# One-input VectorE reductions between the one-hot batches, extended from the first three double tiles to all of them, with a resized scratch tensor for their unread results

A Trainium2 kernel in raw Bass, reviewed for correctness before it was run.

## The reference

~~~python
import numpy as np
import jax
import jax.numpy as jnp
def _softmax(x, axis=-1):
    return jax.nn.softmax(x, axis=axis)
def _gelu(x):
    return jax.nn.gelu(x, approximate=True)
def _silu(x):
    return jax.nn.silu(x)
def _sigmoid(x):
    return jax.nn.sigmoid(x)
def _layernorm(x, axis=-1, eps=1e-05):
    m = jnp.mean(x, axis=axis, keepdims=True)
    v = jnp.var(x, axis=axis, keepdims=True)
    return (x - m) / jnp.sqrt(v + eps)
def _scatter_add(tgt, idx, src, axis=0):
    return tgt.at[idx].add(src)
def _segment_sum(src, seg, n):
    return jax.ops.segment_sum(src, seg, n)
kernel_name = 'mk_gnn_preln_d1_gnn_r8_1a4c0d'
def setup_inputs(seed: int=0):
    np.random.seed(seed)
    _w = jnp.asarray
    def _rec_inputs():
        import jax
        import jax.numpy as jnp
        _gk = jax.random.key(seed)
        x = -0.0005121 + 1.001 * jax.random.normal(jax.random.fold_in(_gk, 1), (6250, 64), jnp.float32)
        _s = jax.random.randint(jax.random.fold_in(_gk, 2), (100000,), 0, 6250, jnp.int32)
        _d = jax.random.randint(jax.random.fold_in(_gk, 3), (100000,), 0, 6250, jnp.int32)
        _loop = jnp.arange(6250, dtype=jnp.int32)
        src = jnp.concatenate([_s, _d, _loop])
        dst = jnp.concatenate([_d, _s, _loop])
        _o = jnp.argsort(dst, stable=True)
        src = src[_o]
        dst = dst[_o]
        edge_attr_64 = -8.16379e-05 + 0.999858 * jax.random.normal(jax.random.fold_in(_gk, 12), (206250, 64), jnp.float32)
        return (x, src, dst, edge_attr_64)
    x, src, dst, edge_attr_64 = _rec_inputs()
    def _L0_gnn_setup():
        import jax, jax.numpy as jnp
        import numpy as np
        N_NODES = 6250
        N_EDGES = 200000
        HID = 64
        key = jax.random.key(seed)
        ks = jax.random.split(key, 8)
        node_feat = jax.random.normal(ks[0], (N_NODES, HID), dtype=jnp.float32)
        edge_feat = jax.random.normal(ks[1], (N_EDGES, HID), dtype=jnp.float32)
        src = jax.random.randint(ks[2], (N_EDGES,), 0, N_NODES, dtype=jnp.int32)
        dst = jax.random.randint(ks[3], (N_EDGES,), 0, N_NODES, dtype=jnp.int32)
        s1 = 1.0 / np.sqrt(HID)
        s2 = 1.0 / np.sqrt(2 * HID)
        W1 = jax.random.uniform(ks[4], (HID, 2 * HID), jnp.float32, -s1, s1)
        b1 = jax.random.uniform(ks[5], (2 * HID,), jnp.float32, -s1, s1)
        W2 = jax.random.uniform(ks[6], (2 * HID, HID), jnp.float32, -s2, s2)
        b2 = jax.random.uniform(ks[7], (HID,), jnp.float32, -s2, s2)
        return {'node_feat': node_feat, 'edge_feat': edge_feat, 'src': src, 'dst': dst, 'W1': W1, 'b1': b1, 'W2': W2, 'b2': b2}
    _L0_gnn_all = _L0_gnn_setup()
    _L0_gnn_in = {k: v for k, v in _L0_gnn_all.items() if k in ('W1', 'b1', 'W2', 'b2')}
    del _L0_gnn_all
    return {'x': x, 'src': src, 'dst': dst, 'edge_attr_64': edge_attr_64, 'L0_gnn_W1': _L0_gnn_in['W1'], 'L0_gnn_b1': _L0_gnn_in['b1'], 'L0_gnn_W2': _L0_gnn_in['W2'], 'L0_gnn_b2': _L0_gnn_in['b2']}
def reference(x, src, dst, edge_attr_64, L0_gnn_W1, L0_gnn_b1, L0_gnn_W2, L0_gnn_b2):
    import jax
    import jax.numpy as jnp
    def _L0_gnn_ref(node_feat, edge_feat, src, dst, W1, b1, W2, b2):
        import jax, jax.numpy as jnp
        import numpy as np
        N_NODES = 6250
        N_EDGES = 200000
        HID = 64
        msg = node_feat[src] + edge_feat
        agg = jax.ops.segment_sum(msg, dst, num_segments=node_feat.shape[0])
        h = jax.nn.relu(agg @ W1 + b1)
        return h @ W2 + b2
    h = jnp.maximum(_layernorm(x, axis=-1), 0.0)
    x = x + _L0_gnn_ref(h, edge_attr_64, src, dst, L0_gnn_W1, L0_gnn_b1, L0_gnn_W2, L0_gnn_b2)
    return x
_drawn_inputs = setup_inputs
def setup_inputs(seed=0):
    import zlib
    import numpy as np
    out = dict(_drawn_inputs(seed))
    spreads = {}
    factors = {'L0_gnn_b1': 7.07, 'L0_gnn_b2': 3.761}
    for name, (base, spread) in spreads.items():
        noise = np.random.default_rng([zlib.crc32(name.encode()), seed]).standard_normal(out[name].shape)
        drawn = base * np.exp(spread * noise) if base else spread * noise
        out[name] = jnp.asarray(drawn.astype(out[name].dtype))
    for name, factor in factors.items():
        out[name] = (out[name] * factor).astype(out[name].dtype)
    return out
~~~

## The kernel before

This version passed the check below.

Parts that the change does not touch are left out, as marked.

~~~python
import numpy as np
import concourse.bass as bass
from concourse import mybir
from contextlib import ExitStack
def build_gnn_layer(nc, x, src, dst, edge, w1, b1, w2, b2, out):
    f32, i32, bf16, f16 = mybir.dt.float32, mybir.dt.int32, mybir.dt.bfloat16, mybir.dt.float16
    ALU = mybir.AluOpType
    ACT = mybir.ActivationFunctionType
    AX = mybir.AxisListType
    P = 128
    N, F = x.shape
    E = dst.shape[0]
    HID = w1.shape[1]
    EPS = 1e-5
    NT = -(-N // P)
    NLAST = N - (NT - 1) * P
    SLOTS = 64
    LAST = NT // 2
    DTS = LAST + 1
    HALF = 56
    assert NT % 2 == 1 and 2 * HALF >= NLAST and HALF % 8 == 0
    ROWP, STEP = 125, 66
    PER = E // ROWP
    PR = PER // STEP
    ROWS = ROWP * PR
    assert ROWS * STEP == E
    ROWS_16, LAST_16 = 112, 96
    CK, KK, W = 18, 2, 24
    CHUNK = P * KK
    RANGE = CK * CHUNK
    SLOT_EDGES = 4
    PIECE = 3
    PIECES = CK // PIECE
    TILES_E = CK * KK
    BATCH = 26
    ROUNDS, STEPS = 5, 15
    HI = 50
    FAR_NODE = -1.0
    LO_SHIFT, LO_BIT, HI_BITS = 9, 0x80, 0x40000000
    LO_STEP = 1 << LO_SHIFT
    H_SCALE = 8192.0
    assert F - 1 < 8 * 8
    BATCHES = [[26, 26, 26, 25, 25], [19, 19, 18]]
    assert sum(BATCHES[0]) == P and sum(BATCHES[1]) == HALF and max(BATCHES[0]) == BATCH
    def batches_of(j):
        return len(BATCHES[j // LAST])
    def batch_pairs(j, b):
        return BATCHES[j // LAST][b]
    def batch_first(j, b):
        return sum(BATCHES[j // LAST][:b])
    def batch_index(j, b):
        return ROUNDS * j + b
    def steps_of(j):
        return 3 * batches_of(j)
    def step_index(j, u):
        return STEPS * j + u
    def step_pairs(j, u):
        pairs = batch_pairs(j, u // 3)
        cuts = [-(-pairs * k // 3) for k in range(4)]
        return cuts[u % 3], cuts[u % 3 + 1]
    def counted_after(n):
        j = min(n // ROUNDS, LAST)
        return step_index(j, 3 * (n - ROUNDS * j) + 2) + 1
    def tiles_in(j):
        return 2 if j < LAST else 1
    def share(number, first, last, turn):
        if not first <= turn <= last:
            return range(0)
        n, t = last - first + 1, turn - first
        return range(number * t // n, number * (t + 1) // n)
    h_dram = nc.dram_tensor("h_rows", (P * NT, F), f32, kind="Internal").ap()
    comb_dram = nc.dram_tensor("comb_rows", (E + SLOTS, 2), i32, kind="Internal").ap()
    ctx = ExitStack()
    with ctx:
        def sb(name, shape, dt=f32):
            return ctx.enter_context(nc.sbuf_tensor(name, shape, dt))
        def ps(name, shape, dt=f32):
            return ctx.enter_context(nc.psum_tensor(name, shape, dt))
        def sem(name):
            return ctx.enter_context(nc.semaphore(name))
        x_sb = sb("x_sb", [P, NT, F])
        h_sb = sb("h_sb", [P, NT, F])
        h_parts = sb("h_parts", [P, NT, 2, F], f16)
        counts = [sb(f"counts{b}", [P, NT, 2 * P], f16) for b in range(2)]
        arena = [counts[b][:, :, :].rearrange("p s q -> p (s q)").bitcast(bf16) for b in range(2)]
        edges = [sb(f"edges{b}", [P, CK, KK * F]) for b in range(SLOT_EDGES)]
        e_hot = [sb(f"e_hot{b}", [P, TILES_E, W]) for b in range(2)]
        lo_hot = [sb(f"lo_hot{b}", [P, BATCH, P], bf16) for b in range(2)]
        hi_hot = [sb(f"hi_hot{b}", [P, BATCH, HI], bf16) for b in range(2)]
        dst_sb = sb("dst_sb", [ROWP, PER + 1], i32)
        comb_sb = arena[0][0:ROWP, 0:4 * PER]
        src_sb = lo_hot[1][:, :, :].rearrange("p i w -> p (i w)")[0:ROWP, 0:2 * PER].bitcast(i32)
        a_eq = arena[0][0:ROWP, 4 * PER:4 * PER + PR * HI]
        assert 4 * PER + PR * HI <= NT * 2 * P and 2 * PER <= BATCH * P
        sq_sb = arena[1][:, 0:2 * NT * F].bitcast(f32).rearrange("p (t f) -> p t f", f=F)
        l_hot = arena[1][0:ROWP, 2 * NT * F:2 * NT * F + PR * P]
        a_lt = arena[1][0:ROWP, 2 * NT * F + PR * P:2 * NT * F + PR * (P + HI)]
        assert 2 * NT * F + PR * (P + HI) <= NT * 2 * P
        agg = arena[0].bitcast(f32)
        comb_words = comb_sb.bitcast(i32).rearrange("p (e q) -> p e q", q=2)[:, :, 0]
        lo_words = e_hot[0][:, :, :].rearrange("p i w -> p (i w)")[:, 0:P].bitcast(i32)
        comb_nodes = comb_sb.bitcast(f32).rearrange("p (e q) -> p e q", q=2)[:, :, 1]
        out_of_order = h_sb[0:ROWP, :, :].rearrange("p t f -> p (t f)")[:, 0:PER]
        first_a = sb("first_a", [ROWP, PR], i32)
        first_b = sb("first_b", [ROWP, PR], i32)
        first_af = sb("first_af", [ROWP, PR, 2], bf16)
        first_bf = sb("first_bf", [ROWP, PR, 2], bf16)
        row_i = sb("row_i", [P, NT], i32)
        row_base = sb("row_base", [P, NT])
        rp_f = sb("rp_f", [P, NT + 1])
        cnt = [sb(f"cnt{b}", [P, 2]) for b in range(2)]
        node_f = sb("node_f", [P, NT + 1])
        g2 = [sb(f"g2_{b}", [P, 2, STEP], i32) for b in range(2)]
        below = [sb(f"below{b}", [P, 2, STEP], bf16) for b in range(2)]
        ell_idx = [sb(f"ell_idx{b}", [P, 2], i32) for b in range(2)]
        ell = [sb(f"ell{b}", [P, 2, SLOTS, 2], i32) for b in range(2)]
        hi_m = [sb(f"hi_m{b}", [P, 2 * SLOTS], bf16) for b in range(2)]
        codes = [sb(f"codes{b}", [P, 2, P, 2], bf16) for b in range(2)]
        r0_f = sb("r0_f", [1, NT])
        r0_i = sb("r0_i", [1, NT], i32)
        dst_rows = [sb(f"dst_rows{b}", [2 * CK, CHUNK], i32) for b in range(2)]
        rel_rows = [sb(f"rel_rows{b}", [2 * CK, CHUNK]) for b in range(2)]
        tile_base = sb("tile_base", [2 * CK, 1])
        rel_sb = [sb(f"rel_sb{b}", [P, 2, CK, KK]) for b in range(2)]
        pad_sb = sb("pad_sb", [SLOTS, 2])
        low_row = sb("low_row", [P, 2, CK])
        win_tab = sb("win_tab", [P, 2, CK, W])
        iota_lo = sb("iota_lo", [P, P], bf16)
        iota_hi = sb("iota_hi", [P, HI], bf16)
        lo_table = sb("lo_table", [P, P], bf16)
        hi_table = sb("hi_table", [P, HI], bf16)
        iota_w = sb("iota_w", [P, W])
        iota_p = sb("iota_p", [P, 1])
        low_raw = sb("low_raw", [P, 20])
        ones = sb("ones", [P, 2 * P])
        ones_b = sb("ones_b", [P, P], bf16)
        wide = sb("wide", [P, 2 * P])
        ident = wide[:, P - 1:2 * P - 1]
        next_a, next_b = wide[:, P:2 * P], wide[:, 0:P]
        ident_b = sb("ident_b", [P, P], bf16)
        unread = sb("unread", [P, 3 * ROUNDS])
        mean = sb("mean", [P, NT])
        shift = sb("shift", [P, NT])
        var = sb("var", [P, NT])
        std = sb("std", [P, NT])
        rstd = sb("rstd", [P, NT])
        eps_col = sb("eps_col", [P, 1])
        w1_sb = sb("w1_sb", [2 * F, HID])
        w2_sb = sb("w2_sb", [HID, F])
        b1_col = sb("b1_col", [HID, 1])
        b2_all = sb("b2_all", [P, F])
        agg_sb = sb("agg_sb", [P, 2 * P])
        hid_sb = sb("hid_sb", [P, 2 * P])
        o_sb = [sb(f"o_sb{b}", [P, 2, F]) for b in range(2)]
        far_w = sb("far_w", [P, 6])
        far_t = sb("far_t", [P, 6])
        far_d = sb("far_d", [P, 3, NT])
        far_c = sb("far_c", [P, 2, 2, CK])
        worst = sb("worst", [P, 1])
        flag_f = sb("flag_f", [1, 1])
        flag_i = sb("flag_i", [1, 1], i32)
        g_dst = sb("g_dst", [P, 1], i32)
        g_src = sb("g_src", [P, 1], i32)
        g_rel = sb("g_rel", [P, 1])
        g_far = sb("g_far", [P, 1])
        g_hot = e_hot[0][:, :, :].rearrange("p i w -> p (i w)")[:, 0:P]
        g_msg = e_hot[1][:, :, :].rearrange("p i w -> p (i w)")[:, 0:2 * F].rearrange("p (m f) -> p m f", m=2)
        count_ps = [ps(f"count_ps{b}", [P, 2, 512]) for b in range(3)]
        sum_ps = [ps(f"sum_ps{b}", [P, 512]) for b in range(2)]
        def hid_ps(f):
            return sum_ps[f % 2][:, 0:2 * P]
        def out_ps(f):
            return sum_ps[f % 2][:, 2 * P:2 * P + 2 * F]
        def codes_ps(j):
            return sum_ps[(j + 1) % 2][:, 3 * P:4 * P].bitcast(bf16)
        def rel_ps(j):
            return sum_ps[j % 2][:, 0:KK * 2 * CK]
        row_ps = sum_ps[0][:, 0:NT]
        shift_ps = sum_ps[LAST % 2][:, 260:261]
        next_ps = sum_ps[LAST % 2][:, 264:264 + NT]
        base_ps = sum_ps[LAST % 2][:, 320:320 + NT]
        worst_ps = sum_ps[(LAST + 1) % 2][:, 3 * P:4 * P]
        SLICES = 4
        CUTS = [NT * s // SLICES for s in range(SLICES + 1)]
        ACT_SLICES = 2
        dst_in, next_in, w_in = sem("dst_in"), sem("next_in"), sem("w_in")
        src_in = sem("src_in")
        x_zero = sem("x_zero")
        x_in = [sem(f"x_in{s}") for s in range(SLICES)]
        const_made, pool_step, dve_step = sem("const_made"), sem("pool_step"), sem("dve_step")
        comb_made, comb_out = sem("comb_made"), sem("comb_out")
        first_made, rows_found, rows_made_idx = sem("first_made"), sem("rows_found"), sem("rows_made_idx")
        mean_made, mean_sub, squared, var_made, std_made, scale_made = (
            sem("mean_made"), sem("mean_sub"), sem("squared"), sem("var_made"), sem("std_made"), sem("scale_made"))
        h_made, h_scaled, h_out, part_made = (
            sem("h_made"), sem("h_scaled"), sem("h_out"), sem("part_made"))
        rest_in_parts = sem("rest_in_parts")
        bias_added = sem("bias_added")
        rows_in = [sem("rows_in0"), sem("rows_in1")]
        below_made, cnt_made, rp_made = sem("below_made"), sem("cnt_made"), sem("rp_made")
        shifted, shift_made = sem("shifted"), sem("shift_made")
        idx_made, r0_set, r0_made = sem("idx_made"), sem("r0_set"), sem("r0_made")
        ell_in = [sem("ell_in0"), sem("ell_in1")]
        matched, turned, codes_made = sem("matched"), sem("turned"), sem("codes_made")
        hots_made, counted, copied = sem("hots_made"), sem("counted"), sem("copied")
        dst_rows_in = [sem("dst_rows_in0"), sem("dst_rows_in1")]
        rel_made, rel_turned, rel_copied, e_hots = sem("rel_made"), sem("rel_turned"), sem("rel_copied"), sem("e_hots")
        edges_in = [sem(f"edges_in{b}") for b in range(SLOT_EDGES)]
        edges_done, sums_done = sem("edges_done"), sem("sums_done")
        agg_copied, hid_made, relu_made = sem("agg_copied"), sem("hid_made"), sem("relu_made")
        rows_made, rows_added = sem("rows_made"), sem("rows_added")
        rows_out = [sem("rows_out0"), sem("rows_out1")]
        far_found, far_read, worst_made, worst_turned, flag_made = (
            sem("far_found"), sem("far_read"), sem("worst_made"), sem("worst_turned"), sem("flag_made"))
        def bc(ap, shape):
            return ap.to_broadcast(shape)
        with nc.Block() as block:
            def x_slice_dmas(s):
                return (CUTS[s] < NT - 1) + 2 * (CUTS[s + 1] == NT)
            row_groups = [slice(0, ROWS_16), slice(ROWS_16, ROWP)]
            last_groups = [slice(0, LAST_16), slice(LAST_16, NLAST)]
            def edge_rows(ap):
                return ap[0:E].rearrange("(p e) -> p e", p=ROWP)
            @block.sync
            def _(sp):
                for rows in row_groups:
                    sp.dma_start(dst_sb[rows, 0:PER], edge_rows(dst)[rows, :]).then_inc(dst_in, 16)
                for rows in row_groups:
                    sp.dma_start(src_sb[rows, :], edge_rows(src)[rows, :]).then_inc(src_in, 16)
                for s in range(SLICES):
                    lo, hi = CUTS[s], CUTS[s + 1]
                    full = min(hi, NT - 1)
                    sp.dma_start(x_sb[:, lo:full, :],
                                 x[lo * P:full * P, :].rearrange("(t p) f -> p t f", p=P)).then_inc(x_in[s], 16)
                    if hi == NT:
                        sp.wait_ge(x_zero, 1)
                        for rows in last_groups:
                            sp.dma_start(x_sb[rows, NT - 1, :], x[(NT - 1) * P:N, :][rows, :]).then_inc(x_in[s], 16)
                def load_edges(j, h, first):
                    t = 2 * j + h
                    if t >= SLOT_EDGES:
                        sp.wait_ge(edges_done, t - SLOT_EDGES + 1)
                    for q in range(PIECES):
                        if j >= 2:
                            spread = step_index(j, q) if h == 1 else step_index(j - 1, STEPS - PIECES + q)
                            sp.wait_ge(counted, spread + 1)
                        c = q * PIECE
# ... lines 248 to 254 left out
                def store_rows(f):
                    sp.wait_ge(rows_added, f + 1)
                    if f < LAST:
                        sp.dma_start(out[2 * f * P:(2 * f + 2) * P, :].rearrange("(h p) f -> p h f", p=P),
                                     o_sb[f % 2][:, :, :]).then_inc(rows_out[f % 2], 16)
                    else:
                        for rows in last_groups:
                            sp.dma_start(out[2 * f * P:N, :][rows, :], o_sb[f % 2][rows, 0, :]
# ... lines 263 to 269 left out
                for j in range(DTS):
                    if j < LAST:
                        sp.wait_ge(r0_made, j + 1)
                        _, firsts = nc.values_load_multi_w_load_instructions(
                            r0_i[0:1, 2 * j:2 * j + 2], engines=[mybir.EngineType.SP], min_val=0, max_val=E - RANGE,
                            skip_runtime_bounds_check_because="held to the last range of edges")
                    else:
                        firsts = [E - RANGE]
                    if j >= 2:
# ... lines 279 to 301 left out
            def _(act):
# ... lines 303 to 334 left out
                def take_codes(j):
                    act.wait_ge(turned, j + 1)
                    if j >= 2:
                        act.wait_ge(hots_made, batch_index(j - 1, 0))
                    nc.scalar.copy(codes[j % 2][:, :, :, :],
                                   bc(codes_ps(j).rearrange("p (c i o) -> p c i o", c=2, o=1), [P, 2, P, 2])
# ... lines 341 to 348 left out
                def copy_agg(f):
                    act.wait_ge(sums_done, f + 1)
                    act.wait_ge(edges_done, min(2 * f + 2, NT))
                    if f >= 1:
                        act.wait_ge(hid_made, f)
                    cols = 2 * P if f < LAST else 2 * HALF
                    nc.scalar.copy(agg_sb[:, 0:cols], sum_ps[f % 2][:, 0:cols]).then_inc(agg_copied, 1)
                def relu(f):
                    act.wait_ge(hid_made, f + 1)
                    act.wait_ge(w_in, 80)
                    if f >= 1:
                        act.wait_ge(rows_made, f)
                    cols = 2 * P if f < LAST else 2 * HALF
                    nc.scalar.activation(hid_sb[:, 0:cols], hid_ps(f)[:, 0:cols], ACT.Relu,
                                         bias=b1_col[:, 0:1]).then_inc(relu_made, 1)
                def copy_counts(j, u):
                    g = step_index(j, u)
                    act.wait_ge(counted, g + 1)
                    half = P if j < LAST else HALF
                    a, b = step_pairs(j, u)
                    first = batch_first(j, u // 3)
# ... lines 370 to 376 left out
                for j in range(DTS + 1):
# ... lines 378 to 380 left out
                    if j == 0:
                        act.wait_ge(comb_out, 48)
                        act.wait_ge(rows_found, 1)
                    for u in range(steps_of(j) if j < DTS else 0):
                        copy_counts(j, u)
                        if u == 2 and f >= 0:
                            relu(f)
                        if j == 0 and u == 2:
                            take_part()
                        if u == 8:
                            take_rel(j)
                        if u == 8 and j + 1 < DTS:
                            take_codes(j + 1)
                relu(DTS - 2)
# ... lines 395 to 397 left out
            def _(pool):
# ... lines 399 to 456 left out
                def gather_slots(j):
# ... lines 458 to 462 left out
                    for h in range(2):
                        rows = HALF if j == LAST and h == 1 else P
                        nc.gpsimd.indirect_dma_start(
                            out=ell[j % 2][0:rows, h, :, :].rearrange("p s w -> p (s w)"), out_offset=None,
# ... lines 467 to 507 left out
            def _(dve):
# ... lines 509 to 593 left out
                        dve.wait_ge(turned, j - 1)
                    words = ell[j % 2][:, :, :, :].rearrange("p h s w -> p (h s w)")
                    nodes, his = words.bitcast(f32)[:, 1::2], words.bitcast(bf16)[:, 1::4]
                    for h in range(2):
                        at = slice(h * SLOTS, (h + 1) * SLOTS)
                        col = 2 * j + h
                        last = nc.vector.scalar_tensor_tensor(out=hi_m[j % 2][:, at], in0=nodes[:, at],
                                                              scalar=node_f[:, col:col + 1], in1=his[:, at],
                                                              op0=ALU.not_equal, op1=ALU.add)
                    last.then_inc(matched, 1)
                def hots(j, b):
                    n = batch_index(j, b)
                    pairs = batch_pairs(j, b)
                    first = batch_first(j, b)
                    dve.wait_ge(codes_made, j + 1)
                    if n >= 2:
                        dve.wait_ge(counted, counted_after(n - 2))
                    def one(out_ap, table_ap, which, width):
                        return nc.vector.tensor_tensor(
                            out_ap.rearrange("p i (a t) -> p i a t", t=2),
                            bc(table_ap.rearrange("p (o a t) -> p o a t", o=1, t=2), [P, pairs, width // 2, 2]),
                            bc(codes[j % 2][:, which, first:first + pairs, :].rearrange("p i (o t) -> p i o t", o=1),
                               [P, pairs, width // 2, 2]), ALU.is_equal)
                    one(lo_hot[n % 2][:, 0:pairs, :], lo_table[:, :], 0, P)
                    one(hi_hot[n % 2][:, 0:pairs, :], hi_table[:, :], 1, HI).then_inc(hots_made, 1)
                def one_input(n):
                    nc.vector.tensor_reduce(unread[:, n:n + 1], iota_w[:, :], AX.X, ALU.max)
                def edge_hots(m, h):
                    dve.wait_ge(rel_copied, m + 1)
                    t = 2 * m + h
                    if m >= 1:
                        dve.wait_ge(edges_done, t - 1)
                    nc.vector.tensor_tensor(
                        e_hot[h][:, :, :].rearrange("p (c k) w -> p c k w", k=KK),
                        bc(win_tab[:, m // LAST, :, :].rearrange("p c (o w) -> p c o w", o=1), [P, CK, KK, W]),
                        bc(rel_sb[m % 2][:, h, :, :].rearrange("p c (k o) -> p c k o", o=1), [P, CK, KK, W]),
                        ALU.is_equal).then_inc(e_hots, 1)
                def add_rows(f):
                    n = tiles_in(f)
                    dve.wait_ge(rows_made, f + 1)
                    dve.wait_ge(bias_added, f + 1)
                    if f >= 2:
                        dve.wait_ge(rows_out[f % 2], 16 * (f // 2))
                    nc.vector.tensor_tensor(o_sb[f % 2][:, 0:n, :],
                                            out_ps(f)[:, 0:n * F].rearrange("p (h f) -> p h f", f=F),
                                            x_sb[:, 2 * f:2 * f + n, :], ALU.add).then_inc(rows_added, 1)
                def limits():
                    nc.vector.memset(far_t[:, 0:1], float(SLOTS))
                    nc.vector.memset(far_t[:, 5:6], 0.0)
                    for v in range(2):
                        nc.vector.tensor_scalar(far_c[:, v, 0, :], low_row[:, v, :], float(W - 1), iota_p[:, 0:1],
                                                ALU.add, ALU.is_lt)
                        last = nc.vector.tensor_scalar(far_c[:, v, 1, :], low_row[:, v, :], iota_p[:, 0:1], None, ALU.is_le)
                    chain(last)
                    chain(nc.vector.tensor_reduce(far_t[:, 1:5], far_c[:, :, :, :], AX.X, ALU.add))
                    nc.vector.tensor_scalar(far_t[:, 1:5:2], far_t[:, 1:5:2], -float(CHUNK), None, ALU.mult)
                    chain(nc.vector.tensor_scalar(far_t[:, 2:5:2], far_t[:, 2:5:2], float(CHUNK), None, ALU.mult))
                def how_far():
                    dve.wait_ge(far_found, 1)
                    nc.vector.tensor_tensor(far_d[:, 0, :], next_ps, rp_f[:, 0:NT], ALU.subtract)
                    chain(nc.vector.tensor_tensor(far_d[:, 1, :], base_ps, rp_f[:, 0:NT], ALU.subtract))
                    dve.sem_inc(far_read, 1)
                    dve.wait_ge(h_out, 16)
                    dve.wait_ge(next_in, 32)
                    nc.vector.memset(far_w[:, :], 0.0)
                    chain(nc.vector.tensor_tensor(out_of_order, dst_sb[:, 0:PER], dst_sb[:, 1:PER + 1], ALU.is_gt))
                    nc.vector.tensor_reduce(far_w[0:ROWP, 5:6], out_of_order, AX.X, ALU.max)
                    chain(nc.vector.tensor_tensor(far_d[:, 2, :], far_d[:, 0, :], far_d[:, 1, :], ALU.subtract))
                    nc.vector.tensor_reduce(far_w[:, 0:1], far_d[:, 0, :], AX.X, ALU.max)
                    nc.vector.tensor_reduce(far_w[:, 1:3], far_d[:, 1:3, 0:NT - 1], AX.X, ALU.max)
                    chain(nc.vector.tensor_copy(far_w[:, 3:5], far_d[:, 1:3, NT - 1]))
                    chain(nc.vector.tensor_tensor(far_w[:, :], far_w[:, :], far_t[:, :], ALU.subtract))
                    nc.vector.tensor_reduce(worst[:, :], far_w[:, :], AX.X, ALU.max).then_inc(worst_made, 1)
                def make_flag():
                    dve.wait_ge(worst_turned, 1)
                    chain(nc.vector.tensor_reduce(flag_f[:, :], worst_ps[0:1, :], AX.X, ALU.max))
                    chain(nc.vector.tensor_scalar(flag_f[:, :], flag_f[:, :], 0.0, 1.0, ALU.max, ALU.min))
                    nc.vector.tensor_copy(flag_i[:, :], flag_f[:, :]).then_inc(flag_made, 1)
                nc.vector.memset(x_sb[:, NT - 1, :], 0.0).then_inc(x_zero, 1)
                nc.vector.memset(eps_col[:, :], EPS)
                find_rows()
                pack_src()
                take_rows()
                for s in range(ACT_SLICES):
                    find_mean(s).then_inc(mean_made, 1)
                for s in range(ACT_SLICES, SLICES - 1):
                    subtract_mean(s)
                count_below(0)
                set_pointers(0)
                subtract_mean(SLICES - 1)
                for s in range(SLICES):
                    variance(s)
                count_below(1)
                set_pointers(1)
                match(0)
                normalize()
                dve.wait_ge(const_made, 3)
                for j in range(DTS):
                    for b in range(batches_of(j)):
                        hots(j, b)
                        if j < 3 and b in ((1, 3, 4), (0, 2, 3), (0, 2, 3))[j]:
                            one_input(batch_index(j, b))
                        if j == 0 and b == 2:
                            rest_of_h()
                        if b == 0 and j >= 1:
                            edge_hots(j - 1, 0)
                        if b == 1 and j >= 1:
                            edge_hots(j - 1, 1)
                        if b == 2 and j + 1 < DTS:
                            match(j + 1)
                        if b == min(3, batches_of(j) - 1) and j >= 2:
                            add_rows(j - 2)
                        if b == 4 and j == LAST - 2:
                            dve.wait_ge(shifted, 1)
                            nc.vector.tensor_copy(ell_idx[LAST % 2][0:HALF, 1:2], shift_ps[0:HALF, :]).then_inc(shift_made, 1)
                        if b == (1 if j + 2 < LAST else 0) and j + 2 < DTS:
                            count_below(j + 2)
                        if b == (2 if j + 2 < LAST else 1) and j + 2 < DTS:
                            set_pointers(j + 2)
                edge_hots(DTS - 1, 0)
                limits()
                how_far()
                add_rows(DTS - 2)
                make_flag()
                add_rows(DTS - 1)
            @block.tensor
            def _(pe):
                pe.wait_ge(first_made, 1)
                for k in range(PR):
                    nc.tensor.matmul(row_ps, l_hot[:, k * P:(k + 1) * P], a_eq[:, k * HI:k * HI + NT],
                                     start=(k == 0), stop=False, skip_group_check=True)
                for k in range(PR):
                    last = nc.tensor.matmul(row_ps, ones_b[0:ROWP, :], a_lt[:, k * HI:k * HI + NT],
                                            start=False, stop=(k == PR - 1), skip_group_check=True)
                last.then_inc(rows_found, 1)
                pe.wait_ge(const_made, 2)
                def turn_codes(j):
                    pe.wait_ge(matched, j + 1)
                    if j >= 1:
                        pe.wait_ge(codes_made, j)
                    if j >= 3:
                        pe.wait_ge(rows_added, j - 2)
                    los = ell[j % 2][:, :, :, :].rearrange("p h s w -> p (h s w)").bitcast(bf16)[:, 0::4]
                    nc.tensor.transpose(codes_ps(j)[:, 0:P], los, ident_b[:, :])
                    nc.tensor.transpose(codes_ps(j)[:, P:2 * P], hi_m[j % 2][:, :], ident_b[:, :]).then_inc(turned, 1)
                def turn_rel(j):
                    n = tiles_in(j) * CK
                    pe.wait_ge(rel_made, j + 1)
                    if j >= 1:
                        pe.wait_ge(rel_copied, j)
                    if j >= 2:
                        pe.wait_ge(rows_added, j - 1)
                    for k in range(KK):
                        last = nc.tensor.transpose(rel_ps(j)[:, k * 2 * CK:k * 2 * CK + n],
                                                   rel_rows[j % 2][0:n, k:CHUNK:KK], ident[0:n, 0:n])
                    last.then_inc(rel_turned, 1)
                def count(j, u):
                    g = step_index(j, u)
                    n = batch_index(j, u // 3)
                    if u % 3 == 0:
                        pe.wait_ge(hots_made, n + 1)
                    if g >= 3:
                        pe.wait_ge(copied, g - 2)
                    a, b = step_pairs(j, u)
                    for i in range(b - a):
                        for h in range(2):
                            rows = slice(h * SLOTS, (h + 1) * SLOTS)
                            last = nc.tensor.matmul(count_ps[u % 3][:, h, i * NT:(i + 1) * NT],
                                                    lo_hot[n % 2][rows, a + i, :], hi_hot[n % 2][rows, a + i, 0:NT],
                                                    start=True, stop=True)
                    last.then_inc(counted, 1)
                def sum_cols(m):
                    return 2 * P if m < LAST else 2 * HALF
                parts = h_parts[:, :, :, :].rearrange("p s a f -> p s (a f)")
                def node_sums(m, his):
                    cols = sum_cols(m)
                    last = None
                    for s in his:
                        last = nc.tensor.matmul(sum_ps[m % 2][:, 0:cols], parts[:, s, :],
                                                counts[m % 2][:, s, 0:cols], start=(s == 0), stop=False,
                                                skip_group_check=True)
                    return last
                def edge_sums(m, h, tiles):
                    t = 2 * m + h
                    for i in tiles:
                        c, k = i // KK, i % KK
                        if i == 0:
                            pe.wait_ge(edges_in[t % SLOT_EDGES], 16 * PIECES * (t // SLOT_EDGES + 1))
                            pe.wait_ge(e_hots, t + 1)
                        low = h * P + lows[m // LAST][c]
                        half = slice(k * F, (k + 1) * F)
                        last = nc.tensor.matmul(sum_ps[m % 2][half, low:low + W],
                                                edges[t % SLOT_EDGES][:, c, k * F:(k + 1) * F], e_hot[h][:, i, :],
                                                start=False, stop=False, skip_group_check=True)
                        if i == TILES_E - 1:
                            last.then_inc(edges_done, 1)
                raw = [31 * (c // 4) + 8 * (c % 4) - 8 for c in range(CK)]
                lows = [[min(max(r, 0), P - W) for r in raw],
                        [min(max(r + NLAST - (31 * 4 + 16), 0), P - W) for r in raw]]
                def hidden(f):
                    cols = 2 * P if f < LAST else 2 * HALF
                    pe.wait_ge(agg_copied, f + 1)
                    if f >= 1:
# ... lines 797 to 799 left out
                def rows(f):
                    pe.wait_ge(relu_made, f + 1)
                    for h in range(tiles_in(f)):
                        n = P if f < LAST else NLAST
                        last = nc.tensor.matmul(out_ps(f)[0:n, h * F:(h + 1) * F], hid_sb[:, h * P:h * P + n], w2_sb[:, :],
                                                start=True, stop=True)
                    last.then_inc(rows_made, 1)
                NODES = [0, 17, 17, 33, 33, 49]
                assert NODES[-1] == NT
                turn_codes(0)
                for j in range(DTS + 1):
                    m, f = j - 1, j - 2
                    for v in range(ROUNDS):
                        for u in range(3 * v, 3 * v + 3):
                            if j < DTS and u < steps_of(j):
                                count(j, u)
                        if f >= 0 and v == 0:
                            if f == 0:
                                pe.wait_ge(w_in, 80)
                            hidden(f)
                        if f >= 0 and v == 1:
                            rows(f)
                        if m >= 0:
# ... lines 823 to 835 left out
                            last = node_sums(m, range(NODES[v], NODES[v + 1]))
                            if v % 2 == 1 and v // 2 < tiles_in(m):
                                edge_sums(m, v // 2, range(TILES_E))
                            if v == ROUNDS - 1:
                                last.then_inc(sums_done, 1)
                        if v == 2 and j + 1 < DTS:
                            turn_codes(j + 1)
                        if v == 2 and j < DTS:
                            turn_rel(j)
                        if j == LAST - 2 and v == 3:
                            pe.wait_ge(rp_made, DTS)
                            pe.wait_ge(codes_made, LAST)
                            pe.wait_ge(rel_copied, LAST - 1)
                            nc.tensor.matmul(shift_ps[0:P - HALF, :], ident[:, HALF:P], rp_f[:, NT - 1:NT],
                                             start=True, stop=True).then_inc(shifted, 1)
                        if j == LAST and v == 3:
                            pe.wait_ge(r0_set, LAST)
                            pe.wait_ge(rel_copied, DTS)
                            nc.tensor.matmul(next_ps, next_a, rp_f[:, 0:NT], start=True, stop=False)
                            nc.tensor.matmul(next_ps, next_b, rp_f[:, 1:NT + 1], start=False, stop=True)
                            nc.tensor.matmul(base_ps, ones[0:1, 0:P], r0_f[0:1, :], start=True, stop=True
                                             ).then_inc(far_found, 1)
                        if j == DTS and v == 2:
                            pe.wait_ge(worst_made, 1)
                            pe.wait_ge(rows_added, DTS - 1)
# ... lines 861 to 869 left out
        G_TILES = E // P
        G_TWICE = (G_TILES + 1) * P - E
        def col(ap, lo):
            return ap[bass.ds(lo, P)].rearrange("(p o) -> p o", o=1)
        def rows_in_tile(t):
            return P if t < NT - 1 else NLAST
        with nc.If(anew):
            with nc.Block() as block:
# ... lines 878 to 988 left out
def kernel(**inputs):
# ... lines 990 to 994 left out
    for name in names:
        a = np.ascontiguousarray(inputs[name])
        arrays[f"in_{name}"] = a
        args.append(nc.dram_tensor(f"in_{name}", a.shape, mybir.dt.from_np(a.dtype), kind="ExternalInput").ap())
    args.append(nc.dram_tensor("out_0", inputs["x"].shape, mybir.dt.float32, kind="ExternalOutput").ap())
# ... lines 1000 to 1002 left out
~~~

## The change

The VectorE loop builds one-hot tables with `tensor_tensor` comparisons that take two SBUF inputs, and between some batches it issues a small `tensor_reduce` with one input whose result nobody uses. These short one-input instructions break up the run of two-input ones, so that work sharing the second SBUF read interface, such as GpSimd's, can get in. The change issues them in every double tile rather than only the first three. The scratch tensor `unread` is resized to one column per double tile, indexed by `j`.

~~~diff
--- before.py
+++ after.py
@@ -137,9 +137,9 @@
         wide = sb("wide", [P, 2 * P])
         ident = wide[:, P - 1:2 * P - 1]
         next_a, next_b = wide[:, P:2 * P], wide[:, 0:P]
         ident_b = sb("ident_b", [P, P], bf16)
-        unread = sb("unread", [P, 3 * ROUNDS])
+        unread = sb("unread", [P, DTS])
         mean = sb("mean", [P, NT])
         shift = sb("shift", [P, NT])
         var = sb("var", [P, NT])
         std = sb("std", [P, NT])
@@ -690,10 +690,10 @@
                 dve.wait_ge(const_made, 3)
                 for j in range(DTS):
                     for b in range(batches_of(j)):
                         hots(j, b)
-                        if j < 3 and b in ((1, 3, 4), (0, 2, 3), (0, 2, 3))[j]:
-                            one_input(batch_index(j, b))
+                        if b in ((1, 3, 4) if j == 0 else (0, 2, 3)):
+                            one_input(j)
                         if j == 0 and b == 2:
                             rest_of_h()
                         if b == 0 and j >= 1:
                             edge_hots(j - 1, 0)
~~~

## The check

The check is the build for the chip, then a run in the instruction-level simulator with its race detector on. The run must end, and the outputs must be finite and agree with the reference within bounds. The ways it can end:

A. it passes
B. a data race: two accesses to the same memory (SBUF, PSUM or DRAM) that nothing orders, a PSUM bank conflict among them
C. a semaphore race: a wait that different increments can meet, or an increment or clear that is not ordered with a wait and can change what the wait sees
D. deadlock or hang: instructions wait on each other for ever, whether the build finds the cycle, the simulator stops, or the run times out
E. NaN or inf turns up in an output or on the way
F. wrong values: finite, but they differ from the reference by more than the check allows
G. a read of memory that was never written or still holds another tile's data, or an access out of bounds
H. the build refuses the kernel: no space, an operand or instruction that the hardware rules do not allow, or a check of the builder such as low-precision accumulation
I. the chip stops the program with an error

## The review, before the run

**Sizes.** N = 6250 gives NT = 49, LAST = 24 and DTS = 25. E = 206250 gives PER = 1650 and PR = 25, and the asserts still hold. `unread` grows from 15 to 25 fp32 columns, 40 bytes more per partition. The listed tensors come to roughly 175 to 180 KiB per partition, under about 208 KiB usable, so space is no concern. `one_input(j)` writes column j ≤ 24, in bounds.

**Trips.** For j = 0 the calls fall at b = 1, 3, 4. For j = 1..23 they fall at b = 0, 2, 3. For j = 24 there are three batches, so only b = 0 and 2 occur. That makes 3 + 69 + 2 = 74 calls against 9 before.

**Semaphores.** `one_input` neither waits nor increments. All counts for `hots_made`, `counted`, `e_hots` and `rows_added` are unchanged. The extra instructions cannot create a cycle, because they wait on nothing.

**Reads.** `iota_w` was already read by the same instruction at j = 0, after `dve.wait_ge(const_made, 3)`. The visible code never writes it later. The instruction has one SBUF input at partition 0, so it does not create the case of two inputs in different quadrants.

**Values.** `unread` is never read. Every call writes the maximum of `iota_w`, so neither order nor overwriting can alter an output.

**The `unread` writes.** This is the place that deserves the least trust. Before, `one_input(batch_index(j, b))` used columns 1, 3, 4, 5, 7, 8, 10, 12, 13, so no two instructions wrote the same bytes. Now all calls of one j write `unread[:, j:j+1]`. Whether anything orders these writes depends on VectorE's waits between them.

- Ordering through `hots`: the wait is `dve.wait_ge(counted, counted_after(n - 2))`. It proves that batch n-2 was counted, hence that its `hi_hot` write finished. The `one_input` of batch n-2 is issued after that write, so the wait does not cover it.
- j = 0, b = 3 to b = 4: after `one_input(0)` at b = 3, no other branch applies (`add_rows` needs j ≥ 2). Next is `hots(0, 4)`, waiting for `codes_made` ≥ 1 and `counted` ≥ 9. The latter is step 8, the last of batch 2, which of the one-hot batches needs only `hots_made` ≥ 3. Neither wait follows from the reduction issued after `hots(0, 3)`. Two comparisons are issued, and then `one_input(0)` writes column 0 again. No semaphore path joins the two writes.
- j = 0, b = 1 to b = 3: `count_below(2)` and `set_pointers(2)` lie between and may contain a covering wait in their omitted bodies. This pair is probably ordered.
- j ≥ 1, b = 0 to b = 2: `edge_hots` waits for older work, and `hots(j, 2)` waits for the count of batch 0, whose `hi_hot` write precedes the reduction. Only the omitted `count_below` could order the pair.

Program order on VectorE is the only remaining argument. The Trainium skill's VectorE page says the drain between instructions is not a data-visibility fence. The measurements there concern read-after-write; a write after a write in one in-order pipe may be harmless on silicon.

The kernel nevertheless orders its overlapping VectorE accesses by semaphores. `chain` follows the write of `far_d[:, 2, :]` although another reduction stands before its reader. The `far_w` memset has a chained instruction before column 5 is rewritten. `lo_hot`, `hi_m` and `e_hot` are rewritten only after a wait on PE. One column per call in the old scratch fits the same rule. A detector that goes by semaphore order would report the repeated column, equal values or not. If it exempts writes in order on one engine, the version passes.

**Other buffers.** PSUM banks, DMA buffers and the `counts` hand-over are untouched.

Chances: A 34%, B 60%, C 1%, D 1%, E 0.5%, F 1%, G 1%, H 1%, I 0.5%.

Forecast: B

## The result

The version failed with a data race.

~~~text
RaceCondition: Single-core race (core 0)
WRITE(unread) without proper synchronization with prior op WRITE(unread) which is DVE instruction #58, but this WRITE is only synchronized with DVE instructions through #50.
Prior Instruction I-4636 : DVE TensorReduce out=[dt.float32@unread_set:[[25, 128], [1, 1]]] in=[dt.float32@iota_w_set:[[24, 128], [1, 24]]] op=AluOpType.max axis=AxisListType.X 
Current Instruction I-4641 : DVE TensorReduce out=[dt.float32@unread_set:[[25, 128], [1, 1]]] in=[dt.float32@iota_w_set:[[24, 128], [1, 24]]] op=AluOpType.max axis=AxisListType.X 
~~~

## The repair

A later version passed the same check. Against the failing version:

~~~diff
--- before.py
+++ after.py
@@ -132,19 +132,19 @@
         iota_w = sb("iota_w", [P, W])
         iota_p = sb("iota_p", [P, 1])
         low_raw = sb("low_raw", [P, 20])
         ones = sb("ones", [P, 2 * P])
         ones_b = sb("ones_b", [P, P], bf16)
         wide = sb("wide", [P, 2 * P])
         ident = wide[:, P - 1:2 * P - 1]
         next_a, next_b = wide[:, P:2 * P], wide[:, 0:P]
         ident_b = sb("ident_b", [P, P], bf16)
-        unread = sb("unread", [P, DTS])
+        unread = sb("unread", [P, ROUNDS * DTS])
         mean = sb("mean", [P, NT])
         shift = sb("shift", [P, NT])
         var = sb("var", [P, NT])
         std = sb("std", [P, NT])
         rstd = sb("rstd", [P, NT])
         eps_col = sb("eps_col", [P, 1])
         w1_sb = sb("w1_sb", [2 * F, HID])
         w2_sb = sb("w2_sb", [HID, F])
         b1_col = sb("b1_col", [HID, 1])
@@ -686,19 +686,19 @@
                 count_below(1)
                 set_pointers(1)
                 match(0)
                 normalize()
                 dve.wait_ge(const_made, 3)
                 for j in range(DTS):
                     for b in range(batches_of(j)):
                         hots(j, b)
                         if b in ((1, 3, 4) if j == 0 else (0, 2, 3)):
-                            one_input(j)
+                            one_input(batch_index(j, b))
                         if j == 0 and b == 2:
                             rest_of_h()
                         if b == 0 and j >= 1:
                             edge_hots(j - 1, 0)
                         if b == 1 and j >= 1:
                             edge_hots(j - 1, 1)
                         if b == 2 and j + 1 < DTS:
                             match(j + 1)
                         if b == min(3, batches_of(j) - 1) and j >= 2:
~~~

## Which parts matter

Each of these was run through the same check:

- only the part of the repair at lines 141 to 141 (from `unread = sb("unread", [P, DTS])`) of the failing version: failed with a data race, as before
- only the part of the repair at lines 695 to 695 (from `one_input(j)`) of the failing version: was refused by the build ("IndexError: slice (Some(25), Some(26), None) for dimension 1 is out of range [0, 25] for [128, 25] /   line 1000, in kernel: build_gnn_layer(nc, *args) /   line 507, in build_gnn_layer: @block.vector")

## Why

The fault is the new column index. `one_input(j)` writes `unread[:, j:j+1]`, so every call within one double tile `j` writes the same four bytes in each partition. Before the change, `one_input(batch_index(j, b))` gave each call its own column. The reduction itself neither waits nor increments, so this check can count two writes to one column as ordered only if some other VectorE wait, or an explicit drain, between them covers the first.

**The pair.** The two named instructions are I-4636 and I-4641, five apart. At `j == 0`, the call at `b` = 3 is the last thing VectorE issues in that batch: `add_rows` needs `j >= 2`, and the other branches belong to other `b`. Then `hots(0, 4)` issues two waits and two comparisons, and the call at `b` = 4 is the fifth instruction. This count assumes that ids follow code order and that waits take an id.

If waits took no id, a gap of five could also appear late in the loop, at `j` = 22 or 23 from `b` = 2 to 3. But `hots` alone issues 220 VectorE comparisons, and 110 increments, before `j` = 22. The message calls the earlier write DVE instruction #58, which is too small for that place.

**Why no wait covers it.** `hots(0, 4)` waits `codes_made` ≥ 1, already passed by `hots(0, 0)`, and `counted` ≥ `counted_after(2)` = 9. Step 8 is the last count of batch 2. PE started that batch after `hots_made` ≥ 3, which the `hi_hot` comparison of `hots(0, 2)` raised. Along this path VectorE is thus known to be finished up to that comparison, and no further. `match(1)`, `hots(0, 3)` and the reduction come after it. This agrees with "only synchronized with DVE instructions through #50" against #58. That #50 is exactly that comparison cannot be confirmed by counting, because the bodies of `rest_of_h`, `set_pointers` and ScalarE's `take_part` are left out.

**The repair.** It restores `one_input(batch_index(j, b))` and widens `unread` to `ROUNDS * DTS` = 125 columns. Since `batch_index` is 5j + b, every call has its own column, and the largest used is 5·24 + 2 = 122. The index change removes the overlap. The width gives it room.

The runs of parts show that both are needed:

- Line 141 alone kept the shared column and raced again.
- Line 695 alone left 25 columns. The calls of `j` = 4 use 20, 22 and 23, and `j` = 5 at `b` = 0 asks for 25, the slice 25 to 26 in the IndexError.

The repair adds no ordering. It makes the writes disjoint, which removes the race rather than hiding it, at a cost of 500 bytes per partition against 100. The widened condition `(1, 3, 4) if j == 0 else (0, 2, 3)` stays in the passing version, so calling the reduction in every double tile was not the fault.

**Not settled.** The report names one pair. Whether the pairs in later double tiles also raced is not shown. Ordering the repeated writes with a wait instead of separate columns was not run.

## On a chip

By the code, no harm to the result would be expected: both writes put the same maximum of `iota_w` into a column that nothing reads, so the order cannot reach an output. The Trainium skill's VectorE page measures stale data only for a read after a write on the same engine. Nothing shown measures two unordered VectorE writes to the same SBUF bytes on a chip.

## The review in hindsight

The review was right, and it named the reported pair. The deciding step was "j = 0, b = 3 to b = 4", where it traced `counted` ≥ 9 back to `hots_made` ≥ 3 and found that the reduction lies after the write so proved. It then asked whether a detector exempts program order on one engine, and used the kernel's own habit of chaining overlapping VectorE accesses to lean against that. The message confirmed it.

Two gaps remain, without effect on the forecast. At `j` = 22 the omitted `set_pointers(24)` also lies between `b` = 0 and `b` = 2, so `count_below` is not the only body that could order that pair. For `j` ≥ 1 it worked through `b` = 0 to `b` = 2 only. The pairs from `b` = 2 to `b` = 3 also share a column, and `hots(j, 3)` waits for the count of batch 1, whose `hi_hot` write again precedes the reduction at `b` = 2; up to `j` = 21 the omitted `set_pointers(j + 2)` lies between them and could hold a covering wait.

## What to carry to other kernels

On VectorE, a scratch output that nobody reads still needs its own bytes per write, or a wait or an explicit drain between writes: this check reported two writes of equal values by one engine. When an index into scratch is made coarser, list which calls now share a slot, and find for each pair the wait that covers the first write. Of the waiting engine's own earlier work, a wait on another engine's progress covers at most what came up to the last of its increments which that engine had waited for, directly or through a third engine. When the index is made finer, resize the tensor with it, since here either half alone failed.
